# A change to a kernel

A Trainium2 kernel in raw Bass. Each change is traced through the code before it is run; then its result is given, and at the end why.

## The inputs

The reference program's inputs, by name, type and shape:

~~~text
x: float32 [4, 1024, 256]
ctx_768: float32 [4, 64, 192]
mask_BxS2_bk0: bool [4, 64]
L0_attn_W_charge: float32 [1, 256]
L0_attn_b_charge: float32 [1]
L0_attn_W_shell: float32 [64, 256]
L0_attn_b_shell: float32 [64]
L0_attn_omega: float32 [32, 64]
L0_attn_rff_bias: float32 [32]
L0_attn_W_combine: float32 [64, 320]
L0_attn_W_v: float32 [256, 256]
L0_attn_b_v: float32 [256]
L0_attn_W_out: float32 [256, 256]
L0_attn_b_out: float32 [256]
L0_attn_log_temp: float32 []
L0_xattn_W_q: float32 [256, 512]
L0_xattn_W_k: float32 [192, 512]
L0_xattn_W_v: float32 [192, 512]
L0_xattn_W_o: float32 [512, 256]
L0_xattn_b_o: float32 [256]
L0_ffn_Wr: float32 [256, 8]
L0_ffn_br: float32 [8]
L0_ffn_W1: float32 [8, 256, 1024]
L0_ffn_b1: float32 [8, 1024]
L0_ffn_W2: float32 [8, 1024, 256]
L0_ffn_b2: float32 [8, 256]
L1_attn_w_q: float32 [16, 64, 256]
L1_attn_w_k: float32 [16, 64, 256]
L1_attn_w_v: float32 [16, 64, 256]
L1_attn_w_o: float32 [256, 1024]
L1_xattn_Wq: float32 [256, 256]
L1_xattn_bq: float32 [256]
L1_xattn_Wkv: float32 [512, 192]
L1_xattn_bkv: float32 [512]
L1_xattn_Wo: float32 [256, 256]
L1_xattn_bo: float32 [256]
L1_ffn_w_gate: float32 [1024, 256]
L1_ffn_w_up: float32 [1024, 256]
L1_ffn_w_down: float32 [256, 1024]
~~~

## The kernel

This version passes the check below. Parts that the changes do not touch are left out, as marked.

~~~python
from contextlib import ExitStack
import math
import concourse.bass as bass
from concourse import mybir
P = 128
B, T, D = 4, 1024, 256
NT = T // P
DC = D // P
HALF = 512
CTX, CK = 192, 64
SHELL, RFF, ORDERS, COMB = 64, 32, 5, 64
FF = 1024
# ... lines 13 to 16 left out
SD = 64
HP = 8
NPH = 6
# ... lines 20 to 23 left out
TWO_PI_LO = 2.0 * math.pi - 6.28125
PI_BELOW = 3.1415925
EPS = 1e-5
# ... lines 27 to 32 stand in the diff
ALU = mybir.AluOpType
ACT = mybir.ActivationFunctionType
AX = mybir.AxisListType
def rows(ap):
    return ap.rearrange("(o n) -> o n", o=1).to_broadcast([P, ap.shape[0]])
def decoder_kernel(nc, a, out):
    ctx = ExitStack()
    with ctx:
        def sb(name, shape, dt=F32, stack=ctx):
            return stack.enter_context(nc.sbuf_tensor(name, shape, dt))
        def sem(name):
            return ctx.enter_context(nc.semaphore(name))
        xin = sb("xin", [P, NT, D])
        x = sb("x", [P, NT, D])
        xn = sb("xn", [P, NT, D])
        xTh = sb("xTh", [P, DC, T], F32R)
        xTl = sb("xTl", [P, DC, T], F32R)
        idf = sb("idf", [P, P])
# ... lines 51 to 88 left out
        wo = sb("wo", [P, HP, D])
# ... lines 90 to 93 left out
        st = sb("st", [P, NT, 6])
        ag = sb("ag", [P, NT, 2])
        rsd = sb("rsd", [P, NT])
        nv = sb("nv", [P, NT])
# ... lines 98 to 104 left out
        ps = ctx.enter_context(nc.psum_tensor("ps", [P, 8, HALF], F32))
# ... lines 106 to 117 left out
        A = arena([
# ... lines 119 to 136 left out
        M = arena([
# ... lines 138 to 141 left out
            ("m_h", [P, 2, HALF], F32),
            ("m_hh", [P, FC, HALF], F32R), ("m_hl", [P, FC, HALF], F32R)])
        L = arena([
# ... lines 145 to 151 stand in the diff
            ("g_t", [P, 2, D], F32), ("g_xq", [P, NT, D], BF16), ("g_xT", [P, DC, T], BF16),
            ("g_g", [P, 2, FF], F32), ("g_h", [P, 2, FF], F32), ("g_r", [P, 2, FF], F32), ("g_hq", [P, 2, FF], BF16),
            ("g_hT", [P, 2, FF], BF16), ("g_hm", [P, 2], F32), ("g_hs", [P, 2], F32), ("g_hi", [P, 2], F32)])
        s_w = sem("s_w")
        s_gc = sem("s_gc")
        s_sa = sem("s_sa")
        s_sv = sem("s_sv")
        s_sp = sem("s_sp")
        s_xin = sem("s_xin")
        s_ctx = sem("s_ctx")
        s_xu = sem("s_xu")
        s_xb = sem("s_xb")
        s_out = sem("s_out")
        s_used = sem("s_used")
        s_xn = sem("s_xn")
        s_tr = sem("s_tr")
        s_hi = sem("s_hi")
        s_lo = sem("s_lo")
        def mm3(pe, o, lh, ll, rh, rl, start, stop):
            pe.matmul(o, lh, rh, start=start, stop=False)
            pe.matmul(o, lh, rl, start=False, stop=False)
            return pe.matmul(o, ll, rh, start=False, stop=stop)
        def f32(ap):
            return ap.bitcast(F32)
        def rsqrt(v, dst, src):
            t1 = nt1[:, 0:src.shape[-1]]
            v.drain()
            v.tensor_scalar(dst.bitcast(I32), src.bitcast(I32), 1, None, ALU.logical_shift_right)
            v.drain()
            v.tensor_scalar(dst.bitcast(I32), dst.bitcast(I32), -1.0, 1597463007.0, ALU.mult, ALU.add)
            for _ in range(3):
                v.drain()
                v.tensor_tensor(t1, dst, dst, ALU.mult)
                v.drain()
                v.scalar_tensor_tensor(out=t1, in0=t1, scalar=-0.5, in1=src, op0=ALU.mult, op1=ALU.mult)
                v.drain()
# ... lines 188 to 210 stand in the diff
                pe.wait_ge(s_xn, b * (NPH * NT) + n * NT + 2 * g + 2)
                if g >= 2:
                    pe.wait_ge(s_lo, b * (NTR * NG) + n * NG + g - 1)
                bank = ps[:, 6 + g % 2, :]
# ... lines 215 to 244 stand in the diff
            return ps[:, 2 * (k % 2):2 * (k % 2) + 2, :].rearrange("p a b -> p (a b)")
        def pieces(i):
            n = i + 1
            return [(j0, min(n, j0 + 4), (j0 // 4 + i) % 2 == 0) for j0 in range(0, n, 4)]
        def count_pieces(bl, upto):
# ... lines 250 to 258 stand in the diff
                if k >= 2:
                    pe.wait_ge(at.s[at.free], base * n_bl + k - 1)
                s = banks_of(k)
                for c0 in range(0, n, HALF):
                    c1 = min(n, c0 + HALF)
                    lhs = q(h)[:, i * P:(i + 1) * P]
                    pe.matmul(s[:, c0:c1], lhs, k1(h)[:, c0:c1], start=True, stop=False)
# ... lines 266 to 309 stand in the diff
                s.wait_ge(at.s["max"], base * n_bl + k + 1)
                if k >= 2:
                    s.wait_ge(at.s["tp"], base * n_bl + k - 1)
                    s.wait_ge(at.s["rc"], base * n_bl + k - 1)
                ins = s.activation(at.pe_[:, k % 2, 0:n], src(k)[:, 0:n], ACT.Exp, bias=nmax[:, k % 2:k % 2 + 1],
# ... lines 315 to 320 stand in the diff
                        if k >= 2:
# ... lines 322 to 334 stand in the diff
                n = (i + 1) * P
                v.wait_ge(at.s["score"], base * n_bl + k + 1)
                if k >= 2:
                    v.wait_ge(at.s["exp"], base * n_bl + k - 1)
# ... lines 339 to 344 stand in the diff
                        if k >= 2:
                            v.wait_ge(at.s["pv"], base * n_bl + k - 1)
                        v.tensor_copy(at.pt_[:, k % 2, j0 * P:j1 * P], ps[:, 4 + j0 // 4, 0:(j1 - j0) * P]).then_inc(at.s["evv"], 1)
            def out_(k):
                v.wait_ge(at.s["exp"], base * n_bl + k + 1)
                v.reciprocal(rec[:, k % 2:k % 2 + 1], sums[:, k % 2:k % 2 + 1]).then_inc(at.s["rc"], 1)
                v.wait_ge(at.s["rc"], base * n_bl + k + 1)
# ... lines 352 to 368 stand in the diff
            for g in range(2):
                for t in range(4):
                    tok = slice((4 * g + t) * P, (4 * g + t + 1) * P)
                    o = ps[:, g, t * 66:(t + 1) * 66]
                    for c in range(DC):
                        last = mm3(pe, o, xTh[:, c, tok], xTl[:, c, tok], wsh_h[:, c, :], wsh_l[:, c, :], c == 0, c == DC - 1)
                last.then_inc(a_sem["sh"], 1)
            for g in range(4):
                if g >= 2:
                    pe.wait_ge(a_sem["va"], b * 4 + g - 1)
                for t in range(2):
                    tok = slice((2 * g + t) * P, (2 * g + t + 1) * P)
# ... lines 381 to 385 left out
            for g in range(2):
                for t in range(4):
                    last = pe.transpose(ps[:, 4 + g, t * P:(t + 1) * P], A["a_shn"][:, 4 * g + t, :], idf[:])
                last.then_inc(a_sem["st"], 1)
            pe.wait_ge(a_sem["stl"], b * 2 + 2)
            for g in range(2):
                cols = slice(g * HALF, (g + 1) * HALF)
# ... lines 393 to 395 left out
            pe.wait_ge(a_sem["va"], b * 4 + 4)
            for t in range(NT):
                tok = slice(t * P, (t + 1) * P)
                if t >= 2:
                    pe.wait_ge(a_sem["ya"], b * NT + t - 1)
                last = mm3(pe, ps[:, 2 + t % 2, 0:ORDERS * COMB], A["a_phh"][:, tok], A["a_phl"][:, tok], wc_h[:], wc_l[:], True, True)
                last.then_inc(a_sem["y"], 1)
            pe.wait_ge(a_sem["phd"], b + 1)
            for g in range(2):
                for t in range(4):
                    last = pe.transpose(ps[:, 4 + g, t * P:(t + 1) * P], A["a_phi"][:, 4 * g + t, :], idf[:])
# ... lines 407 to 413 stand in the diff
                s.copy(A["a_v"][:, 2 * g:2 * g + 2, :].rearrange("p t d -> p (t d)"), ps[:, 2 + g % 2, :]).then_inc(a_sem["va"], 1)
            s.wait_ge(a_sem["shv"], b * 2 + 2)
            s.activation(A["a_q"][:], A["a_sh"][:, :, 64], ACT.Tanh).then_inc(a_sem["q"], 1)
            for g in range(2):
                s.wait_ge(a_sem["st"], b * 2 + g + 1)
                s.copy(A["a_shTh"][:, g * HALF:(g + 1) * HALF], ps[0:SHELL, 4 + g, :]).then_inc(a_sem["sth"], 1)
# ... lines 420 to 422 left out
            s.activation(A["a_phs"][:], A["a_r"][:], ACT.Sin, bias=cosb[:], scale=coss[:]).then_inc(a_sem["sin"], 1)
            s.wait_ge(a_sem["sin"], b + 1)
            s.copy(A["a_phh"][:], A["a_phs"][:]).then_inc(a_sem["drop"], 1)
            for t in range(NT):
                s.wait_ge(a_sem["y"], b * NT + t + 1)
                s.copy(A["a_y"][:, t, :], ps[:, 2 + t % 2, 0:ORDERS * COMB]).then_inc(a_sem["ya"], 1)
            for g in range(2):
                cols = slice(g * HALF, (g + 1) * HALF)
                s.wait_ge(a_sem["pt"], b * 2 + g + 1)
                s.copy(A["a_k1"][:, cols], ps[:, 4 + g, :]).then_inc(a_sem["k1"], 1)
            s.wait_ge(a_sem["k1"], b * 2 + 2)
            s.copy(A["a_qs"][0:64, :], f32(A["a_k1"][0:64, :])).then_inc(a_sem["qs"], 1)
            att_a(s, AT0, bl0, b, lambda k: A["a_sm"][:, k % 2, :])
        def a_v(v, b):
# ... lines 437 to 451 left out
            for g in range(2):
                cols = slice(g * HALF, (g + 1) * HALF)
# ... lines 454 to 470 left out
            v.tensor_tensor(A["a_phl"][:], A["a_phs"][:], f32(A["a_phh"][:]), ALU.subtract).then_inc(a_sem["ph"], 1)
            v.wait_ge(a_sem["q"], b + 1)
            for m in range(ORDERS - 2, -1, -1):
                for t in range(NT):
                    if m == ORDERS - 2:
                        v.wait_ge(a_sem["ya"], b * NT + t + 1)
                    src = A["a_y"][:, t, (m + 1) * COMB:(m + 2) * COMB] if m == ORDERS - 2 else A["a_acc"][:, t, :]
                    dst = A["a_phi"][:, t, 0:COMB] if m == 0 else A["a_acc"][:, t, :]
                    v.scalar_tensor_tensor(out=dst, in0=src, scalar=A["a_q"][:, t:t + 1],
                                           in1=A["a_y"][:, t, m * COMB:(m + 1) * COMB], op0=ALU.mult, op1=ALU.add)
                v.drain()
            v.tensor_copy(A["a_phi"][:, :, COMB:2 * COMB], A["a_phi"][:, :, 0:COMB]).then_inc(a_sem["phd"], 1)
            for g in range(2):
                cols = slice(g * HALF, (g + 1) * HALF)
                v.wait_ge(a_sem["k1"], b * 2 + g + 1)
                v.tensor_tensor(A["a_k2"][:, cols], ps[:, 4 + g, :], f32(A["a_k1"][:, cols]), ALU.subtract)
# ... lines 487 to 489 left out
            def rows_scaled(k, i, n):
                v.tensor_tensor(A["a_sm"][:, k % 2, 0:n], banks_of(k)[:, 0:n], decay[:, T - n:T], ALU.mult).then_inc(AT0.s["soft"], 1)
                v.wait_ge(AT0.s["soft"], b * len(bl0) + k + 1)
# ... lines 493 to 500 stand in the diff
                self.hpc = P // hd
                self.nc_ = heads // self.hpc
                self.W = heads * CK
                self.nb = self.W // HALF
                self.pairs = heads // 2
                self.s = {k: sem(f"{name}_{k}") for k in
                          ("kv", "kvT", "bd", "m", "mh", "ml", "u", "uh", "ul", "br", "bh", "b2",
                           "sc", "mx", "sm", "ex", "su", "pn", "tp", "th", "tl", "pv")}
        C0 = Cross("x0", 1, XH0, XD0)
        C1 = Cross("x1", 4, XH1, XD1)
        def cross_w(cr):
            if cr is C0:
                return x0_wq, x0_wk, x0_wv, x0_wo, X["c_kB"], X["c_vB"], blk0
            return x1_wq, x1_wk, x1_wv, x1_wo, X["c_kC"], X["c_vC"], blk1
        def x_pe_prep(pe, cr, b):
            wq, wk, wv, wo, kB, vB, _ = cross_w(cr)
            q = cr.s
            pe.wait_ge(s_ctx, b * 48 + 48)
            pe.wait_ge(s_xu, b * (NPH * NT) + cr.n * NT)
# ... lines 520 to 544 left out
        def x_a_prep(s, cr, b):
# ... lines 546 to 548 left out
            src = ps[:, 2:2 + DC * cr.nb, :].rearrange("p (c n) w -> p c (n w)", c=DC)
# ... lines 550 to 556 left out
        def x_v_prep(v, cr, b):
            _, _, _, _, kB, vB, blk = cross_w(cr)
# ... lines 559 to 582 left out
            for dc in range(DC):
                src = ps[:, 2 + dc * cr.nb:2 + (dc + 1) * cr.nb, :].rearrange("p n w -> p (n w)")
# ... lines 585 to 606 left out
        def x_pe(pe, cr, b):
# ... lines 608 to 611 left out
            def score(t):
                tok = slice(t * P, (t + 1) * P)
                if t >= 2:
                    pe.wait_ge(q["sm"], b * NT + t - 1)
                for n in range(cr.nb):
                    cols = slice(n * HALF, (n + 1) * HALF)
# ... lines 618 to 625 left out
            def turn(t):
# ... lines 627 to 632 left out
            def pv(t):
# ... lines 634 to 637 left out
                for j in range(cr.pairs):
                    cols = slice(j * P, (j + 1) * P)
# ... lines 640 to 649 left out
        def x_a(s, cr, b):
            q = cr.s
            nb4 = cr.pairs // 4
            def exp(t):
                s.wait_ge(q["sm"], b * NT + t + 1)
                if t >= 2:
                    s.wait_ge(q["pn"], b * NT + t - 1)
                s.activation(X["c_pe"][:, t % 2, 0:cr.W], X["c_sm"][:, t % 2, 0:cr.W], ACT.Exp).then_inc(q["ex"], 1)
# ... lines 658 to 666 left out
        def x_v(v, cr, b):
            q = cr.s
            nb4 = cr.pairs // 4
            def soft(t):
                v.wait_ge(q["sc"], b * NT + t + 1)
                src = x_banks(cr, t).rearrange("p (h k) -> p h k", k=CK)
# ... lines 673 to 676 left out
                v.tensor_tensor(X["c_sm"][:, t % 2, 0:cr.W].rearrange("p (h k) -> p h k", k=CK), src,
                                X["c_mx"][:, t % 2, 0:cr.h].unsqueeze(2).to_broadcast([P, cr.h, CK]), ALU.subtract).then_inc(q["sm"], 1)
# ... lines 679 to 686 left out
            soft(1)
            sum_(0)
            for t in range(NT):
# ... lines 690 to 692 left out
                if t >= 2:
                    v.wait_ge(q["pv"], b * NT + t - 1)
                v.tensor_tensor(X["c_tl"][:, t % 2, 0:cr.W], ps[:, 4:4 + nb4, :].rearrange("p a w -> p (a w)"),
                                f32(X["c_th"][:, t % 2, 0:cr.W]), ALU.subtract).then_inc(q["tl"], 1)
                if t + 2 < NT:
                    soft(t + 2)
                if t == 0:
# ... lines 700 to 705 stand in the diff
            g.tensor_tensor(x[:], x[:], bias[:].unsqueeze(1).to_broadcast([P, NT, D]), ALU.add).then_inc(s_xb, 1)
            for t in range(NT):
                g.wait_ge(q["su"], b * NT + t + 1)
                if t >= 2:
                    g.wait_ge(q["tp"], b * NT + t - 1)
                g.tensor_tensor(X["c_pn"][:, t % 2, 0:cr.W].rearrange("p (h k) -> p h k", k=CK),
                                X["c_pe"][:, t % 2, 0:cr.W].rearrange("p (h k) -> p h k", k=CK),
                                X["c_re"][:, t % 2, 0:cr.h].unsqueeze(2).to_broadcast([P, cr.h, CK]), ALU.mult).then_inc(q["pn"], 1)
        m_sem = {k: sem(f"m_{k}") for k in
                 ("mean", "meanv", "sc", "idx", "w1", "w2", "w1h", "w1l", "w2h", "w2l", "up", "h", "hh", "hl", "dn", "seen")}
        def m_pe(pe, b):
            pe.wait_ge(s_xn, b * (NPH * NT) + 3 * NT)
            pe.wait_ge(s_xu, b * (NPH * NT) + 2 * NT)
# ... lines 719 to 729 left out
            for hf in range(2):
                cols = slice(hf * HALF, (hf + 1) * HALF)
# ... lines 732 to 743 left out
                for t in range(4):
# ... lines 745 to 748 left out
                    for f in range(FC):
                        tok = slice(t * P, (t + 1) * P)
# ... lines 751 to 764 left out
        def m_v(v, b):
# ... lines 766 to 775 left out
            v.tensor_tensor(M["m_w1l"][:], M["m_w1"][:], f32(M["m_w1h"][:]), ALU.subtract).then_inc(m_sem["w1l"], 1)
            v.wait_ge(m_sem["w2h"], b + 1)
            v.tensor_tensor(M["m_w2l"][:], M["m_w2"][:], f32(M["m_w2h"][:]), ALU.subtract).then_inc(m_sem["w2l"], 1)
            v.wait_ge(s_xb, b * 4 + 3)
            for n in range(2 * FC):
# ... lines 781 to 785 left out
                v.tensor_tensor(M["m_hl"][:, n % FC, :], M["m_h"][:, n % 2, :], f32(M["m_hh"][:, n % FC, :]), ALU.subtract).then_inc(m_sem["hl"], 1)
                if n % FC == FC - 1:
                    for t in range(4):
# ... lines 789 to 794 stand in the diff
            g.tensor_tensor(x[:], x[:], M["m_b2"][:].unsqueeze(1).to_broadcast([P, NT, D]), ALU.add).then_inc(s_xb, 1)
        def m_sp(sp, b):
            sp.wait_ge(m_sem["idx"], b + 1)
            sp.sem_inc(m_sem["seen"], 1)
            e = sp.value_load(M["m_idx"][0:1, 0:1], min_val=0, max_val=EXPERTS - 1)
            sp.dma_start(M["m_w1"][:], a["m_w1"][bass.ds(e, 1)].rearrange("o (c p) f -> p (o c) f", p=P)).then_inc(m_sem["w1"], 16)
# ... lines 801 to 884 stand in the diff
                    pe.wait_ge(s_xu, b * (NPH * NT) + 3 * NT + t - 1)
                for c in range(HP):
                    last = pe.matmul(ps[:, 6 + t % 2, 0:D], L["l_oT"][:, c, tok], wo[:, c, :], start=c == 0, stop=c == HP - 1)
                last.then_inc(l_sem["wo"], 1)
        def l_v_end(v, b):
# ... lines 890 to 895 stand in the diff
        def g_pe(pe, b):
            for g in range(2):
                pe.wait_ge(g_sem["xq"], b * NT + 4 * g + 4)
                o = psb(6 + g)
                for c in range(DC):
                    for t in range(4):
                        last = pe.transpose(o[:, c * HALF + t * P:c * HALF + (t + 1) * P], G["g_xq"][:, 4 * g + t, c * P:(c + 1) * P], idb[:])
                last.then_inc(g_sem["tp"], 1)
            pe.wait_ge(g_sem["xT"], b * 2 + 2)
            def updown(t):
                tok = slice(t * P, (t + 1) * P)
# ... lines 907 to 932 left out
        def g_v(v, b):
# ... lines 934 to 948 left out
            def hidden(t):
# ... lines 950 to 953 left out
                hm, hs, hi = G["g_hm"][:, t % 2:t % 2 + 1], G["g_hs"][:, t % 2:t % 2 + 1], G["g_hi"][:, t % 2:t % 2 + 1]
# ... lines 955 to 972 left out
        def g_a(s, b):
            for g in range(2):
                s.wait_ge(g_sem["tp"], b * 2 + g + 1)
                s.copy(G["g_xT"][:, :, g * HALF:(g + 1) * HALF], psb(6 + g).rearrange("p (c w) -> p c w", c=DC)).then_inc(g_sem["xT"], 1)
            def silu(t):
# ... lines 978 to 980 left out
                s.activation(G["g_g"][:, t % 2, :], ps[:, 0:2, :].rearrange("p a w -> p (a w)"), ACT.Silu,
                             scale=G["g_ig"][:, t:t + 1]).then_inc(g_sem["si"], 1)
# ... lines 983 to 1055 left out
        def setup_v(v):
# ... lines 1057 to 1059 left out
            scale = math.sqrt(2.0 / (2 * RFF)) * math.sqrt(math.exp(-0.5))
# ... lines 1061 to 1096 left out
            v.tensor_tensor(bvo[:], ps[:, 2, 0:D], S["s_bo"][:], ALU.add).then_inc(s_sv, 1)
# ... lines 1098 to 1108 left out
        @block.sync
        def _(sp):
            for dst, src in loads:
# ... lines 1112 to 1117 stand in the diff
                sp.dma_start(ctxT[:, 0, :], a["ctxT"][bass.ds(b, 1), 0:P].rearrange("o c k -> (o c) k")).then_inc(s_ctx, 16)
                sp.dma_start(ctxT[0:64, 1, :], a["ctxT"][bass.ds(b, 1), P:CTX].rearrange("o c k -> (o c) k")).then_inc(s_ctx, 16)
                sp.dma_start(mrow4[:], a["mask"][bass.ds(b, 1)]).then_inc(s_ctx, 16)
                m_sp(sp, b)
                with sp.Fori(0, HP) as hp:
                    sp.wait_ge(s_xu, b * (NPH * NT) + 3 * NT)
# ... lines 1124 to 1129 stand in the diff
            setup_g(g)
            g.wait_ge(s_sv, SV)
            g.sem_inc(s_out, 16)
            with g.Fori(0, B) as b:
                g.wait_ge(s_out, b * 16 + 16)
                g.wait_ge(s_xn, b * (NPH * NT) + NT)
# ... lines 1136 to 1141 stand in the diff
            setup_a(s)
            s.wait_ge(s_sv, SV)
            with s.Fori(0, B) as b:
                ln_a(s, b, 0)
                a_a(s, b)
                x_a_prep(s, C0, b)
                ln_a(s, b, 1)
# ... lines 1149 to 1156 stand in the diff
                g_a(s, b)
                s.wait_ge(s_xu, b * (NPH * NT) + NPH * NT)
                s.dma_start(out[bass.ds(b, 1)].rearrange("o (t p) d -> p (o t) d", p=P), x[:]).then_inc(s_out, 16)
        @block.vector
        def _(v):
            setup_v(v)
            with v.Fori(0, B) as b:
                ln_v(v, b, 0, xin)
# ... lines 1165 to 1185 stand in the diff
            setup_pe(pe)
            pe.wait_ge(s_sv, SV)
            with pe.Fori(0, B) as b:
                ln_pe(pe, b, 0)
                a_pe(pe, b)
                x_pe_prep(pe, C0, b)
                ln_pe(pe, b, 1)
# ... lines 1193 to 1201 stand in the diff
                x_pe(pe, C1, b)
                g_pe(pe, b)
def kernel(**inputs):
# ... lines 1205 to 1260 left out
~~~

## The check

Each version is built for the chip and then run in the instruction-level simulator with its race detector on. The run must end, and the outputs must be finite and agree with the reference within bounds. A version can fail by a data race, a semaphore race, a deadlock, NaN or inf, wrong values, a read of memory that it has not written, or a refusal by the build. The simulator fills memory that was never written with NaN and refuses most reads of bytes that still belong to an earlier tile.

## Change 1, to the kernel above

~~~diff
--- before.py
+++ after.py
@@ -27,6 +27,7 @@
 F32 = mybir.dt.float32
 F32R = mybir.dt.float32r
 BF16 = mybir.dt.bfloat16
+F16 = mybir.dt.float16
 I32 = mybir.dt.int32
 U32 = mybir.dt.uint32
 U8 = mybir.dt.uint8
@@ -145,7 +146,8 @@
             ("l_w", [P, 3, DC, P], F32), ("l_wh", [P, 3, DC, P], F32R), ("l_wl", [P, 3, DC, P], F32R),
             ("l_q0", [P, T], F32R), ("l_q1", [P, T], F32R),
             ("l_k10", [P, T], F32R), ("l_k11", [P, T], F32R), ("l_k20", [P, T], F32R), ("l_k21", [P, T], F32R),
-            ("l_v", [P, NT, P], F32), ("l_pe", [P, 2, T], F32), ("l_pt", [P, 2, T], F32), ("l_o", [P, NT, P], F32),
+            ("l_v", [P, 3, NT, P], BF16), ("l_vr", [P, NT, P], F32),
+            ("l_pe", [P, 2, T], F32), ("l_pt", [P, 2, 2, T], F16), ("l_o", [P, NT, P], F32),
             ("l_oT", [P, HP, T], F32)])
         G = arena([
             ("g_amx", [P, NT], F32), ("g_s", [P, NT], F32), ("g_inv", [P, NT], F32), ("g_ig", [P, NT], F32), ("g_iu", [P, NT], F32),
@@ -188,23 +190,32 @@
                 v.scalar_tensor_tensor(out=dst, in0=t1, scalar=1.5, in1=dst, op0=ALU.add, op1=ALU.mult)
             v.drain()
         NG = NT // 2
-        def ln_v(v, b, n, src):
-            for t in range(NT):
-                if n == 0:
-                    if t == 0:
-                        v.wait_ge(s_xin, b * 16 + 16)
-                else:
-                    v.wait_ge(s_xu, b * (NPH * NT) + (n - 1) * NT + t + 1)
-                v.bn_stats(st[:, t, :], src[:, t, :])
-            v.drain()
-            for t in range(NT):
+        def ln_order(n):
+            return list(range(NT - 1, -1, -1)) if n == 1 else list(range(NT))
+        def ln_step(v, b, n, src, k):
+            order = ln_order(n)
+            if n == 0:
+                if k == 0:
+                    v.wait_ge(s_xin, b * 16 + 16)
+            else:
+                v.wait_ge(s_xu, b * (NPH * NT) + (n - 1) * NT + k + 1)
+            v.bn_stats(st[:, order[k], :], src[:, order[k], :])
+            if k % 4 < 3:
+                return
+            four = order[k - 3:k + 1]
+            lo = min(four)
+            v.drain()
+            for t in four:
                 v.bn_aggr(ag[:, t, :], st[:, t, :])
             v.drain()
-            v.tensor_scalar(nv[:], ag[:, :, 1], EPS, None, ALU.add)
-            rsqrt(v, rsd[:], nv[:])
-            for t in range(NT):
+            v.tensor_scalar(nv[:, lo:lo + 4], ag[:, lo:lo + 4, 1], EPS, None, ALU.add)
+            rsqrt(v, rsd[:, lo:lo + 4], nv[:, lo:lo + 4])
+            for t in four:
                 v.tensor_scalar(xn[:, t, :], src[:, t, :], ag[:, t, 0:1], rsd[:, t:t + 1],
                                 ALU.subtract, ALU.mult).then_inc(s_xn, 1)
+        def ln_v(v, b, n, src):
+            for k in range(NT):
+                ln_step(v, b, n, src, k)
         NTR = NPH - 1
         def ln_pe(pe, b, n):
             for g in range(NG):
@@ -215,30 +226,33 @@
                 for c in range(DC):
                     for t in range(2):
                         o = bank[:, c * 256 + t * P:c * 256 + (t + 1) * P]
-                        last = pe.transpose(o, xn[:, 2 * g + t, c * P:(c + 1) * P], idf[:])
+                        tile = min(ln_order(n)[2 * g:2 * g + 2]) + t
+                        last = pe.transpose(o, xn[:, tile, c * P:(c + 1) * P], idf[:])
                 last.then_inc(s_tr, 1)
-        def ln_group(g):
+        def ln_group(n, g):
             bank = ps[:, 6 + g % 2, :].rearrange("p (c t) -> p c t", c=DC)
-            cols = slice(g * 256, (g + 1) * 256)
+            first = min(ln_order(n)[2 * g:2 * g + 2])
+            cols = slice(first * P, (first + 2) * P)
             return bank, cols
         def ln_a(s, b, n):
             for g in range(NG):
-                bank, cols = ln_group(g)
+                bank, cols = ln_group(n, g)
                 s.wait_ge(s_tr, b * (NTR * NG) + n * NG + g + 1)
                 s.copy(xTh[:, :, cols], bank).then_inc(s_hi, 1)
         def ln_lo(v, b, n):
             for g in range(NG):
-                bank, cols = ln_group(g)
+                bank, cols = ln_group(n, g)
                 v.wait_ge(s_hi, b * (NTR * NG) + n * NG + g + 1)
                 v.tensor_tensor(xTl[:, :, cols], bank, f32(xTh[:, :, cols]), ALU.subtract).then_inc(s_lo, 1)
         def ln_done(b, n):
             return b * (NTR * NG) + n * NG + NG
         class Attention:
-            def __init__(self, name, width, probs, probsT, free):
+            def __init__(self, name, width, probs, probsT, free, split):
                 self.w = width
                 self.pe_, self.pt_ = probs, probsT
                 self.free = free
-                self.s = {k: sem(f"{name}_{k}") for k in ("score", "soft", "max", "exp", "tp", "eva", "evv", "pv", "o", "rc")}
+                self.split = split
+                self.s = {k: sem(f"{name}_{k}") for k in ("score", "soft", "max", "exp", "tp", "eva", "evv", "pv", "o", "rc", "p1", "p2")}
         def blocks(heads):
             return [(h, i) for h in range(heads) for i in range(NT - 1, -1, -1)]
         def banks_of(k):
@@ -250,9 +264,12 @@
             act = sum(1 for _, i in bl[:upto] for p_ in pieces(i) if p_[2])
             vec = sum(1 for _, i in bl[:upto] for p_ in pieces(i) if not p_[2])
             return act, vec
-        def att_pe(pe, at, bl, base, q, k1, k2, val, ocol, extra=None, extra_at=-1):
+        def att_pe(pe, at, bl, base, q, k1, k2, val, hooks={}):
             n_bl = len(bl)
             n_act, n_vec = count_pieces(bl, n_bl)
+            def hook(name, k):
+                if (name, k) in hooks:
+                    hooks[name, k]()
             def score(k):
                 h, i = bl[k]
                 n = (i + 1) * P
@@ -266,44 +283,52 @@
                     last = pe.matmul(s[:, c0:c1], lhs, k2(h)[:, c0:c1], start=False, stop=c1 < n)
                 last = pe.matmul(s[:, n - P:n], idb[:], causal[:], start=False, stop=True)
                 last.then_inc(at.s["score"], 1)
+            def copied(k):
+                if at.split:
+                    pe.wait_ge(at.s["p2"], base * n_bl + k)
+                    return
+                a, v = count_pieces(bl, k)
+                if a:
+                    pe.wait_ge(at.s["eva"], base * n_act + a)
+                if v:
+                    pe.wait_ge(at.s["evv"], base * n_vec + v)
             def turn(k):
                 h, i = bl[k]
                 pe.wait_ge(at.s["exp"], base * n_bl + k + 1)
-                a0, v0 = count_pieces(bl, k)
                 if k >= 1:
-                    if a0:
-                        pe.wait_ge(at.s["eva"], base * n_act + a0)
-                    if v0:
-                        pe.wait_ge(at.s["evv"], base * n_vec + v0)
+                    copied(k)
                 for j in range(i + 1):
                     o = ps[:, 4 + j // 4, (j % 4) * P:(j % 4 + 1) * P]
                     last = pe.transpose(o, at.pe_[:, k % 2, j * P:(j + 1) * P], idf[:])
                 last.then_inc(at.s["tp"], 1)
             def pv(k):
                 h, i = bl[k]
-                a1, v1 = count_pieces(bl, k + 1)
-                if a1:
-                    pe.wait_ge(at.s["eva"], base * n_act + a1)
-                if v1:
-                    pe.wait_ge(at.s["evv"], base * n_vec + v1)
+                copied(k + 1)
                 if k >= 2:
                     pe.wait_ge(at.s["o"], base * n_bl + k - 1)
                 o = ps[:, 6 + k % 2, 0:at.w]
                 for j in range(i + 1):
-                    last = pe.matmul(o, at.pt_[:, k % 2, j * P:(j + 1) * P], val(h, j), start=j == 0, stop=j == i)
+                    cols = slice(j * P, (j + 1) * P)
+                    if at.split:
+                        parts = [(0, 0), (0, 1), (0, 2), (1, 0), (1, 1)]
+                        for n, (pp, vv) in enumerate(parts):
+                            last = pe.matmul(o, at.pt_[:, k % 2, pp, cols], val(h, j, vv), start=j == 0 and n == 0,
+                                             stop=j == i and n == len(parts) - 1)
+                    else:
+                        last = pe.matmul(o, at.pt_[:, k % 2, cols], val(h, j), start=j == 0, stop=j == i)
                 last.then_inc(at.s["pv"], 1)
             score(0)
             score(1)
-            if extra is not None:
-                extra()
             for k in range(n_bl):
+                hook("turn", k)
                 turn(k)
                 if k + 2 < n_bl:
                     score(k + 2)
+                hook("pv", k)
                 pv(k)
-        def att_a(s, at, bl, base, src):
+                hook("end", k)
+        def att_a(s, at, bl, base, src, hooks={}):
             n_bl = len(bl)
-            n_act, n_vec = count_pieces(bl, n_bl)
             def exp(k):
                 h, i = bl[k]
                 n = (i + 1) * P
@@ -315,6 +340,13 @@
                                    accum_out=sums[:, k % 2:k % 2 + 1])
                 ins.then_inc(at.s["exp"], 1)
             def copy_out(k):
+                n = (bl[k][1] + 1) * P
+                if at.split:
+                    s.wait_ge(at.s["tp"], base * n_bl + k + 1)
+                    if k >= 2:
+                        s.wait_ge(at.s["pv"], base * n_bl + k - 1)
+                    s.copy(at.pt_[:, k % 2, 0, 0:n], turned(n)).then_inc(at.s["p1"], 1)
+                    return
                 for j0, j1, mine in pieces(bl[k][1]):
                     if mine:
                         s.wait_ge(at.s["tp"], base * n_bl + k + 1)
@@ -322,13 +354,16 @@
                             s.wait_ge(at.s["pv"], base * n_bl + k - 1)
                         s.copy(at.pt_[:, k % 2, j0 * P:j1 * P], ps[:, 4 + j0 // 4, 0:(j1 - j0) * P]).then_inc(at.s["eva"], 1)
             exp(0)
-            if n_bl > 1:
-                exp(1)
+            exp(1)
             for k in range(n_bl):
                 copy_out(k)
                 if k + 2 < n_bl:
                     exp(k + 2)
-        def att_v(v, at, bl, base, scale_rows, finish, soft_on_max):
+                if k in hooks:
+                    hooks[k]()
+        def turned(n):
+            return ps[:, 4:6, :].rearrange("p a w -> p (a w)")[:, 0:n]
+        def att_v(v, at, bl, base, scale_rows, finish, hooks={}):
             n_bl = len(bl)
             def maximum(k):
                 h, i = bl[k]
@@ -339,6 +374,13 @@
                 src = scale_rows(k, i, n)
                 v.tensor_reduce(nmax[:, k % 2:k % 2 + 1], src, AX.X, ALU.max, negate=True).then_inc(at.s["max"], 1)
             def copy_out(k):
+                n = (bl[k][1] + 1) * P
+                if at.split:
+                    v.wait_ge(at.s["p1"], base * n_bl + k + 1)
+                    if k >= 2:
+                        v.wait_ge(at.s["pv"], base * n_bl + k - 1)
+                    v.tensor_tensor(at.pt_[:, k % 2, 1, 0:n], turned(n), at.pt_[:, k % 2, 0, 0:n], ALU.subtract).then_inc(at.s["p2"], 1)
+                    return
                 for j0, j1, mine in pieces(bl[k][1]):
                     if not mine:
                         v.wait_ge(at.s["tp"], base * n_bl + k + 1)
@@ -352,17 +394,18 @@
                 v.wait_ge(at.s["pv"], base * n_bl + k + 1)
                 finish(k, bl[k][0], bl[k][1], ps[:, 6 + k % 2, 0:at.w], rec[:, k % 2:k % 2 + 1]).then_inc(at.s["o"], 1)
             maximum(0)
-            if n_bl > 1:
-                maximum(1)
+            maximum(1)
             for k in range(n_bl):
                 copy_out(k)
                 if k + 2 < n_bl:
                     maximum(k + 2)
                 out_(k)
+                if k in hooks:
+                    hooks[k]()
         a_sem = {k: sem(f"a_{k}") for k in
                  ("sh", "shv", "q", "shn", "st", "sth", "stl", "pr", "u", "ab", "sin", "ph", "y", "ya", "v", "va", "phi", "phd",
                   "pt", "k1", "k2", "qs", "drop")}
-        AT0 = Attention("at0", D, A["a_pe"], A["a_pt"], "soft")
+        AT0 = Attention("at0", D, A["a_pe"], A["a_pt"], "soft", False)
         bl0 = blocks(1)
         def a_pe(pe, b):
             pe.wait_ge(s_lo, ln_done(b, 0))
@@ -407,7 +450,7 @@
                 last.then_inc(a_sem["pt"], 1)
             pe.wait_ge(a_sem["qs"], b * 2 + 2)
             att_pe(pe, AT0, bl0, b, lambda h: A["a_qs"], lambda h: A["a_k1"], lambda h: A["a_k2"],
-                   lambda h, j: A["a_v"][:, j, :], None)
+                   lambda h, j: A["a_v"][:, j, :])
         def a_a(s, b):
             for g in range(4):
                 s.wait_ge(a_sem["v"], b * 4 + g + 1)
@@ -493,8 +536,9 @@
                 return A["a_sm"][:, k % 2, 0:n]
             def finish(k, h, i, o, r):
                 v.scalar_tensor_tensor(out=x[:, i, :], in0=o, scalar=r, in1=x[:, i, :], op0=ALU.mult, op1=ALU.add).then_inc(s_xu, 1)
-                return v.engine_nop() if False else v.drain()
-            att_v(v, AT0, bl0, b, rows_scaled, finish, False)
+                return v.drain()
+            att_v(v, AT0, bl0, b, rows_scaled, finish,
+                  hooks={k: (lambda k=k: ln_step(v, b, 1, x, k)) for k in range(NT)})
         class Cross:
             def __init__(self, name, n, heads, hd):
                 self.n, self.h, self.hd = n, heads, hd
@@ -700,6 +744,7 @@
                     v.wait_ge(s_xb, b * 4 + (2 if cr is C0 else 4))
                 v.wait_ge(q["pv"], b * NT + t + 1)
                 v.tensor_tensor(x[:, t, :], x[:, t, :], ps[:, 6 + t % 2, 0:D], ALU.add).then_inc(s_xu, 1)
+                ln_step(v, b, cr.n + 1, x, t)
         def x_g(g, cr, b, bias):
             q = cr.s
             g.wait_ge(s_xn, b * (NPH * NT) + (cr.n + 1) * NT)
@@ -789,6 +834,7 @@
                         k = n // FC * 4 + t
                         v.wait_ge(m_sem["dn"], b * NT + k + 1)
                         v.tensor_tensor(x[:, k, :], x[:, k, :], ps[:, 4 + k % 2, 0:D], ALU.add).then_inc(s_xu, 1)
+                        ln_step(v, b, 3, x, k)
         def m_g(g, b):
             g.wait_ge(s_xn, b * (NPH * NT) + 3 * NT)
             g.wait_ge(m_sem["w1"], b * 48 + 48)
@@ -801,84 +847,158 @@
             sp.dma_start(M["m_b1"][:], a["m_b1"][bass.ds(e, 1)].rearrange("o p f -> p (o f)")).then_inc(m_sem["w1"], 16)
             sp.dma_start(M["m_b2"][:], a["m_b2"][bass.ds(e, 1)].to_broadcast([P, D])).then_inc(m_sem["w1"], 16)
             sp.dma_start(M["m_w2"][:], a["m_w2"][bass.ds(e, 1)].rearrange("o (c p) f -> p (o c) f", p=P)).then_inc(m_sem["w2"], 16)
-        AT1 = Attention("at1", SD, L["l_pe"], L["l_pt"], "exp")
+        AT1 = Attention("at1", SD, L["l_pe"], L["l_pt"], "exp", True)
         bl1 = blocks(2)
-        l_sem = {k: sem(f"l_{k}") for k in ("w", "wh", "wl", "qk", "hi", "lo", "v", "va", "ot", "oh", "wo")}
+        l_sem = {k: sem(f"l_{k}") for k in ("w", "wh", "wl", "q", "k", "qh", "kh", "ql", "kl", "dup", "v", "va", "vr", "v2", "v3", "ot", "oh", "wo")}
         LQ = [L["l_q0"], L["l_q1"]]
         LK1 = [L["l_k10"], L["l_k11"]]
         LK2 = [L["l_k20"], L["l_k21"]]
-        def l_pe_body(pe, it):
-            pe.wait_ge(l_sem["wl"], it + 2)
-            for m in range(2):
-                for hf in range(2):
-                    cols = slice(hf * HALF, (hf + 1) * HALF)
-                    for c in range(DC):
-                        last = mm3(pe, ps[:, 2 * m + hf, :], L["l_wh"][:, m, c, :], L["l_wl"][:, m, c, :], xTh[:, c, cols], xTl[:, c, cols],
-                                   c == 0, c == DC - 1)
-                last.then_inc(l_sem["qk"], 1)
-            def values():
-                for g in range(2):
-                    for t in range(4):
-                        tok = slice((4 * g + t) * P, (4 * g + t + 1) * P)
-                        for c in range(DC):
-                            last = mm3(pe, ps[:, 4 + g, t * P:(t + 1) * P], xTh[:, c, tok], xTl[:, c, tok], L["l_wh"][:, 2, c, :],
-                                       L["l_wl"][:, 2, c, :], c == 0, c == DC - 1)
-                    last.then_inc(l_sem["v"], 1)
-                pe.wait_ge(l_sem["va"], it * 2 + 2)
-            pe.wait_ge(l_sem["lo"], it * 6 + 6)
+        NB1 = len(bl1)
+        def own(h):
+            return (slice(0, 64), slice(64, 128)) if h == 0 else (slice(64, 128), slice(0, 64))
+        def qk_banks(m):
+            return ps[:, 0:2, :] if m == 0 else ps[:, 2:4, :]
+        def wide(ap):
+            return ap.rearrange("p (a w) -> p a w", a=2)
+        def l_proj(pe, n, m, b):
+            for hf in range(2):
+                cols = slice(hf * HALF, (hf + 1) * HALF)
+                for c in range(DC):
+                    last = mm3(pe, qk_banks(m)[:, hf, :], L["l_wh"][:, m, c, :], L["l_wl"][:, m, c, :], xTh[:, c, cols], xTl[:, c, cols],
+                               c == 0, c == DC - 1)
+            last.then_inc(l_sem["q" if m == 0 else "k"], 1)
+        def l_values(pe, g):
+            for t in range(4):
+                tok = slice((4 * g + t) * P, (4 * g + t + 1) * P)
+                for c in range(DC):
+                    last = mm3(pe, ps[:, 5 - g, t * P:(t + 1) * P], xTh[:, c, tok], xTl[:, c, tok], L["l_wh"][:, 2, c, :],
+                               L["l_wl"][:, 2, c, :], c == 0, c == DC - 1)
+            last.then_inc(l_sem["v"], 1)
+        def l_w_a(s, n):
+            s.wait_ge(l_sem["w"], n * 16 + 16)
+            s.copy(L["l_wh"][:], L["l_w"][:]).then_inc(l_sem["wh"], 1)
+        def l_w_v(v, n):
+            v.wait_ge(l_sem["wh"], n + 1)
+            v.tensor_tensor(L["l_wl"][:], L["l_w"][:], f32(L["l_wh"][:]), ALU.subtract).then_inc(l_sem["wl"], 1)
+        def l_q_a(s, n):
+            s.wait_ge(l_sem["q"], n + 1)
+            for h in range(2):
+                mine, _ = own(h)
+                s.activation(wide(LQ[h][mine, :]), qk_banks(0)[mine], ACT.Copy, scale=0.125).then_inc(l_sem["qh"], 1)
+        def l_k_a(s, n):
+            s.wait_ge(l_sem["k"], n + 1)
+            for h in range(2):
+                mine, _ = own(h)
+                s.copy(wide(LK1[h][mine, :]), qk_banks(1)[mine]).then_inc(l_sem["kh"], 1)
+        def l_q_v(v, n):
+            for h in range(2):
+                mine, other = own(h)
+                v.wait_ge(l_sem["qh"], n * 2 + h + 1)
+                v.scalar_tensor_tensor(out=wide(LQ[h][other, :]), in0=qk_banks(0)[mine], scalar=0.125, in1=wide(f32(LQ[h][mine, :])),
+                                       op0=ALU.mult, op1=ALU.subtract).then_inc(l_sem["ql"], 1)
+        def l_k_v(v, n):
+            for h in range(2):
+                mine, _ = own(h)
+                v.wait_ge(l_sem["kh"], n * 2 + h + 1)
+                v.tensor_tensor(wide(LK2[h][mine, :]), qk_banks(1)[mine], wide(f32(LK1[h][mine, :])), ALU.subtract).then_inc(l_sem["kl"], 1)
+        def l_k_sp(sp, n):
+            for h in range(2):
+                mine, other = own(h)
+                sp.wait_ge(l_sem["kl"], n * 2 + h + 1)
+                sp.dma_start(f32(LK1[h][other, :]), f32(LK1[h][mine, :])).then_inc(l_sem["dup"], 16)
+                sp.dma_start(f32(LK2[h][other, :]), f32(LK2[h][mine, :])).then_inc(l_sem["dup"], 16)
+        def l_v_a(s, n, pair_before):
+            for g in range(2):
+                s.wait_ge(l_sem["v"], n * 2 + g + 1)
+                if pair_before is not None:
+                    s.wait_ge(AT1.s["pv"], pair_before)
+                s.copy(L["l_v"][:, 0, 4 * g:4 * g + 4, :].rearrange("p t d -> p (t d)"), ps[:, 5 - g, :]).then_inc(l_sem["va"], 1)
+        def l_v_v(v, n):
+            for g in range(2):
+                t4 = slice(4 * g, 4 * g + 4)
+                v.wait_ge(l_sem["va"], n * 2 + g + 1)
+                v.tensor_tensor(L["l_vr"][:, t4, :].rearrange("p t d -> p (t d)"), ps[:, 5 - g, :],
+                                L["l_v"][:, 0, t4, :].rearrange("p t d -> p (t d)"), ALU.subtract).then_inc(l_sem["vr"], 1)
+                v.wait_ge(l_sem["vr"], n * 2 + g + 1)
+                v.tensor_copy(L["l_v"][:, 1, t4, :], L["l_vr"][:, t4, :]).then_inc(l_sem["v2"], 1)
+        def l_v_g(g_, n):
+            for g in range(2):
+                t4 = slice(4 * g, 4 * g + 4)
+                g_.wait_ge(l_sem["v2"], n * 2 + g + 1)
+                g_.tensor_tensor(L["l_v"][:, 2, t4, :], L["l_vr"][:, t4, :], L["l_v"][:, 1, t4, :], ALU.subtract).then_inc(l_sem["v3"], 1)
+        def l_pe_first(pe, b):
+            n = b * HP
+            pe.wait_ge(s_lo, ln_done(b, 3))
+            pe.wait_ge(l_sem["wl"], n + 2)
+            l_proj(pe, n, 0, b)
+            l_proj(pe, n, 1, b)
+            l_values(pe, 0)
+            l_values(pe, 1)
+        def l_pe_body(pe, it, b, more):
+            pe.wait_ge(l_sem["ql"], it * 2 + 2)
+            pe.wait_ge(l_sem["dup"], it * 64 + 64)
+            def before_turn():
+                pe.wait_ge(l_sem["vr"], it * 2 + 2)
+            def before_pv():
+                pe.wait_ge(l_sem["v3"], it * 2 + 2)
+            def before_pv0():
+                before_pv()
+                pe.wait_ge(l_sem["oh"], it * 2 + 2)
+            def next_qk():
+                pe.wait_ge(l_sem["wl"], it + 3)
+                pe.wait_ge(AT1.s["exp"], it * NB1 + NB1 - 1)
+                l_proj(pe, it + 1, 0, b)
+                pe.wait_ge(AT1.s["exp"], it * NB1 + NB1)
+                l_proj(pe, it + 1, 1, b)
+            hooks = {("turn", 0): before_turn, ("pv", 0): before_pv0}
+            if more:
+                hooks["end", NB1 - 3] = next_qk
+                hooks["pv", NB1 - 2] = lambda: l_values(pe, 0)
             att_pe(pe, AT1, bl1, it, lambda h: LQ[h], lambda h: LK1[h], lambda h: LK2[h],
-                   lambda h, j: L["l_v"][:, j, h * SD:(h + 1) * SD], None, extra=values)
-            pe.wait_ge(AT1.s["o"], (it + 1) * len(bl1))
+                   lambda h, j, part: L["l_v"][:, part, j, h * SD:(h + 1) * SD], hooks)
+            if more:
+                l_values(pe, 1)
+            pe.wait_ge(AT1.s["o"], it * NB1 + NB1)
             for g in range(2):
                 for t in range(4):
-                    last = pe.transpose(ps[:, 4 + g, t * P:(t + 1) * P], L["l_o"][:, 4 * g + t, :], idf[:])
+                    last = pe.transpose(ps[:, 6 + g, t * P:(t + 1) * P], L["l_o"][:, 4 * g + t, :], idf[:])
                 last.then_inc(l_sem["ot"], 1)
-            pe.wait_ge(l_sem["oh"], it * 2 + 2)
-        def l_a_body(s, it, hp):
-            s.wait_ge(l_sem["w"], it * 16 + 16)
-            s.copy(L["l_wh"][:], L["l_w"][:]).then_inc(l_sem["wh"], 1)
-            for m in range(2):
-                src = ps[:, 2 * m:2 * m + 2, :].rearrange("p a w -> p (a w)")
-                s.wait_ge(l_sem["qk"], it * 2 + m + 1)
-                for h in range(2):
-                    hr = src[h * SD:(h + 1) * SD, :]
-                    if m == 0:
-                        s.activation(LQ[h][0:64, :], hr, ACT.Copy, scale=0.125).then_inc(l_sem["hi"], 1)
-                    else:
-                        s.copy(LK1[h][0:64, :], hr).then_inc(l_sem["hi"], 1)
-                        s.copy(LK1[h][64:128, :], hr).then_inc(l_sem["hi"], 1)
-            for g in range(2):
-                s.wait_ge(l_sem["v"], it * 2 + g + 1)
-                s.copy(L["l_v"][:, 4 * g:4 * g + 4, :].rearrange("p t d -> p (t d)"), ps[:, 4 + g, :]).then_inc(l_sem["va"], 1)
-            att_a(s, AT1, bl1, it, lambda k: banks_of(k))
+        def l_a_first(s, b):
+            n = b * HP
+            l_w_a(s, n)
+            l_q_a(s, n)
+            l_k_a(s, n)
+            l_v_a(s, n, None)
+        def l_a_body(s, it, hp, more):
+            hooks = {}
+            if more:
+                hooks = {5: lambda: l_w_a(s, it + 1), NB1 - 3: lambda: l_q_a(s, it + 1), NB1 - 2: lambda: l_k_a(s, it + 1)}
+            att_a(s, AT1, bl1, it, banks_of, hooks)
+            if more:
+                l_v_a(s, it + 1, it * NB1 + NB1)
             for g in range(2):
                 s.wait_ge(l_sem["ot"], it * 2 + g + 1)
                 s.copy(L["l_oT"][:, bass.ds(hp, 1), g * HALF:(g + 1) * HALF].rearrange("p o w -> p (o w)"),
-                       ps[:, 4 + g, :]).then_inc(l_sem["oh"], 1)
-        def l_v_body(v, it, hp):
-            v.wait_ge(l_sem["wh"], it + 1)
-            v.tensor_tensor(L["l_wl"][:], L["l_w"][:], f32(L["l_wh"][:]), ALU.subtract).then_inc(l_sem["wl"], 1)
-            n = 0
-            for m in range(2):
-                src = ps[:, 2 * m:2 * m + 2, :].rearrange("p a w -> p (a w)")
-                for h in range(2):
-                    hr = src[h * SD:(h + 1) * SD, :]
-                    if m == 0:
-                        n += 1
-                        v.wait_ge(l_sem["hi"], it * 6 + n)
-                        v.scalar_tensor_tensor(out=LQ[h][64:128, :], in0=hr, scalar=0.125, in1=f32(LQ[h][0:64, :]),
-                                               op0=ALU.mult, op1=ALU.subtract).then_inc(l_sem["lo"], 1)
-                    else:
-                        n += 2
-                        v.wait_ge(l_sem["hi"], it * 6 + n)
-                        v.tensor_tensor(LK2[h][0:64, :], hr, f32(LK1[h][0:64, :]), ALU.subtract).then_inc(l_sem["lo"], 1)
-                        v.tensor_tensor(LK2[h][64:128, :], hr, f32(LK1[h][64:128, :]), ALU.subtract).then_inc(l_sem["lo"], 1)
+                       ps[:, 6 + g, :]).then_inc(l_sem["oh"], 1)
+        def l_v_first(v, b):
+            n = b * HP
+            l_w_v(v, n)
+            l_q_v(v, n)
+            l_k_v(v, n)
+            l_v_v(v, n)
+        def l_v_body(v, it, more):
             def plain(k, i, n_):
                 return banks_of(k)[:, 0:n_]
             def finish(k, h, i, o, r):
                 return v.tensor_scalar(L["l_o"][:, i, h * SD:(h + 1) * SD], o, r, None, ALU.mult)
-            att_v(v, AT1, bl1, it, plain, finish, True)
+            hooks = {}
+            if more:
+                hooks = {5: lambda: l_w_v(v, it + 1), NB1 - 3: lambda: l_q_v(v, it + 1), NB1 - 2: lambda: l_k_v(v, it + 1)}
+            att_v(v, AT1, bl1, it, plain, finish, hooks)
+            if more:
+                l_v_v(v, it + 1)
         def l_pe_end(pe, b):
+            pe.wait_ge(l_sem["oh"], b * 2 * HP + 2 * HP + 2)
             for t in range(NT):
                 tok = slice(t * P, (t + 1) * P)
                 if t >= 2:
@@ -890,6 +1010,7 @@
             for t in range(NT):
                 v.wait_ge(l_sem["wo"], b * NT + t + 1)
                 v.tensor_tensor(x[:, t, :], x[:, t, :], ps[:, 6 + t % 2, 0:D], ALU.add).then_inc(s_xu, 1)
+                ln_step(v, b, 4, x, t)
         g_sem = {k: sem(f"g_{k}") for k in ("xq", "tp", "xT", "gt", "up", "si", "gh", "h", "hq", "ht", "hT", "dn")}
         def psb(bank):
             return ps[:, bank, :].bitcast(BF16)
@@ -1112,6 +1233,7 @@
                 sp.dma_start(dst, src).then_inc(s_w, 16)
             sp.sem_inc(s_used, 1)
             sp.sem_inc(l_sem["wl"], 1)
+            sp.sem_inc(l_sem["oh"], 2)
             with sp.Fori(0, B) as b:
                 sp.wait_ge(s_used, b + 1)
                 sp.dma_start(xin[:], a["x"][bass.ds(b, 1)].rearrange("o (t p) d -> p (o t) d", p=P)).then_inc(s_xin, 16)
@@ -1124,6 +1246,7 @@
                     it = b * HP + hp
                     sp.wait_ge(l_sem["wl"], it + 1)
                     sp.dma_start(L["l_w"][:], a["l_w"][bass.ds(hp, 1)].rearrange("o p m c e -> p (o m) c e")).then_inc(l_sem["w"], 16)
+                    l_k_sp(sp, it)
             sp.wait_ge(s_out, 16 * B + 16)
         @block.gpsimd
         def _(g):
@@ -1136,6 +1259,8 @@
                 g.tensor_tensor(x[:], xin[:], bvo[:].unsqueeze(1).to_broadcast([P, NT, D]), ALU.add).then_inc(s_xb, 1)
                 x_g(g, C0, b, x0_bo)
                 m_g(g, b)
+                with g.Fori(0, HP) as hp:
+                    l_v_g(g, b * HP + hp)
                 x_g(g, C1, b, x1_bo)
         @block.scalar
         def _(s):
@@ -1149,8 +1274,10 @@
                 x_a(s, C0, b)
                 m_a(s, b)
                 ln_a(s, b, 3)
-                with s.Fori(0, HP) as hp:
-                    l_a_body(s, b * HP + hp, hp)
+                l_a_first(s, b)
+                with s.Fori(0, HP - 1) as hp:
+                    l_a_body(s, b * HP + hp, hp, True)
+                l_a_body(s, b * HP + HP - 1, HP - 1, False)
                 x_a_prep(s, C1, b)
                 ln_a(s, b, 4)
                 x_a(s, C1, b)
@@ -1165,21 +1292,18 @@
                 ln_lo(v, b, 0)
                 a_v(v, b)
                 x_v_prep(v, C0, b)
-                ln_v(v, b, 1, x)
                 ln_lo(v, b, 1)
                 x_v(v, C0, b)
-                ln_v(v, b, 2, x)
                 m_v(v, b)
-                ln_v(v, b, 3, x)
                 ln_lo(v, b, 3)
-                with v.Fori(0, HP) as hp:
-                    l_v_body(v, b * HP + hp, hp)
+                l_v_first(v, b)
+                with v.Fori(0, HP - 1) as hp:
+                    l_v_body(v, b * HP + hp, True)
+                l_v_body(v, b * HP + HP - 1, False)
                 l_v_end(v, b)
                 x_v_prep(v, C1, b)
-                ln_v(v, b, 4, x)
                 ln_lo(v, b, 4)
                 x_v(v, C1, b)
-                ln_v(v, b, 5, x)
                 g_v(v, b)
         @block.tensor
         def _(pe):
@@ -1193,9 +1317,10 @@
                 x_pe(pe, C0, b)
                 m_pe(pe, b)
                 ln_pe(pe, b, 3)
-                with pe.Fori(0, HP) as hp:
-                    pe.wait_ge(s_lo, ln_done(b, 3))
-                    l_pe_body(pe, b * HP + hp)
+                l_pe_first(pe, b)
+                with pe.Fori(0, HP - 1) as hp:
+                    l_pe_body(pe, b * HP + hp, b, True)
+                l_pe_body(pe, b * HP + HP - 1, b, False)
                 l_pe_end(pe, b)
                 x_pe_prep(pe, C1, b)
                 ln_pe(pe, b, 4)
~~~

### Trace

1. Hunks in order.
 - F16 is added. L: `l_v` becomes three BF16 parts, `l_vr` is new, `l_pt` becomes [P,2,2,T] F16.
 - `ln_v` is split into `ln_step`, normalising four tiles at once; n == 1 runs in reverse order. `ln_pe`, `ln_group`, `ln_a` and `ln_lo` follow that order.
 - `Attention` gets `split`, `p1`, `p2`; `att_pe`, `att_a`, `att_v` get hooks, `copied`, `turned`.
 - LN 1 to 5 are fused into the loops that update `x`.
 - The L phase is pipelined: new semaphores q, k, qh, kh, ql, kl, dup, vr, v2, v3; the next pair's projections use banks 0-3, its values banks 5 and 4, the output transposes banks 6 and 7.
 - SP copies the K halves, GpSimd computes V part 2, `oh` starts at 2, and each engine peels first and last trips.

2. LN order. Block k of `bl0` finishes tile 7-k. `ln_step(v, b, 1, x, k)` waits `s_xu` for k+1 and reads `order[k]` = 7-k. After k=3, tiles 7..4 get `xn` and four increments; PE g=0 waits NT+2 and reads tiles 6,7; the middle g=2 waits NT+6 and reads 2,3; g=3 reads 0,1. Columns use the same minimum. `rsqrt` gets four-wide slices; the drains stand before `bn_aggr`, before `nv`, and inside `rsqrt`. Consistent.

3. Do early `xn` writes overtake readers of the former `xn`? `ln_lo(v, b, 1)` precedes `x_v` on VectorE, and its `s_hi` wait follows the PE transposes. For n=3 the first increments come at m's k=3, after the projections made from LN 2 for the first half of the tokens. GpSimd rewrites `x` only after `s_xn` reaches (n+1)*NT, so no tile is still being normalised. This closes.

4. What did late `s_xn` protect? Before, `ln_v(v, b, 1, x)` stood after `x_v_prep`, so `ln_pe(1)` wrote banks 6 and 7 after VectorE's preparation. Now those increments come during AT0, and g=0,1 have no `s_lo` wait. PE still runs `x_pe_prep` first, which waits for all `s_xu`, so the attention outputs in 6/7 are read. The printed preparation reads start at bank 2: `ps[:, 2:2 + DC * cr.nb, :]`. Two score buffers in banks 0-3 allow nb at most 2, so that range ends at bank 5. Whether other preparation results sit in 6/7 is in left-out lines. The printed part shows no conflict; a residual risk stays here, and for n=4.

5. First L trip, it=0. SP loads `l_w` after `s_xu` 24 and `wl` 1. ACT makes wh 1, VectorE wl 2, PE waits n+2 = 2. Projections fill banks 0/1 and 2/3, values 5 and 4. qh reaches 2, ql 2, kh 2, kl 2, and four DMAs bring dup to 64. The body waits ql 2 and dup 64, so scores overwrite banks 0-3 only after both engines read them. `before_turn` waits vr 2, protecting banks 4/5. `before_pv0` waits v3 2 and oh 2, which the initial increment meets.

6. Are the operands right? For h=0 hi q is rows 0:64, lo q 64:128; for h=1 reversed. The DMAs copy k hi and k lo to the other half, so both score matmuls cover hi and lo q. The DMAs are f32 to f32, so no cast on SP. GpSimd's `l_v_g` touches SBUF only. VectorE ops have at most one PSUM input, and SBUF outputs may be F16/BF16. The PV matmul pairs F16 with BF16; the Trainium skill does not say that the two 16-bit formats must match. Five products keep P to two fp16 parts and V to three bf16 parts; the omitted (1,2) term is negligible.

7. Hook at k=13 of 16. PE has issued score(15), then waits wl it+3 and exp it*16+15, so score 14 in banks 0/1 is consumed; projection 0 goes there. exp it*16+16 frees banks 2/3 for projection 1. Could this cycle? ACT issues exp(15) before hook 13. It needs max 16 and rc 14: VectorE performs maximum(15), then out_(13), whose pv 14 PE issued before the hook. No cycle. q increments after score(15), and the Trainium skill's TensorE page says matmuls complete in program order, so rewriting LQ is safe. K writes wait on the later k; the DMA waits on kl.

8. Hook pv 14: `l_values(pe, 0)` writes bank 5. Its last attention use was k=11 (i=4), and turn(14) waited p2 for blocks through 13. Blocks 14 and 15 read bank 4 only. `l_values(pe, 1)` takes bank 4 after `copied(16)`. ACT overwrites `l_v` part 0 after pv it*16+16; `va` orders VectorE behind it, and PE's earlier v3 wait covers GpSimd's reads. The next turn(0) waits vr. Closed.

9. Weights. Hook 5 rewrites `l_wh` for it+1; `l_v_a` for the current pair waited v at it*2+2, so its values matmuls are finished. The DMA into `l_w` waits wl it+2, after both readers. SP's order, load then `l_k_sp(it)` then load it+1, gives w before hook 5. Last trip it=7: trip 6 prepared it; `more` is false; SP and GpSimd run eight trips. Next batch starts n=8 with wl 10 required, reached after nine products plus the seed.

10. Banks 6/7: output transposes wait o it*16+16, the next pv(0) waits oh it*2+2, and `l_pe_end` waits b*16+18. `l_o` is rewritten only after later pv matmuls, hence after the transposes. dup ends each trip complete before new DMAs start, so its increments do not mix.

11. Split copies. ACT's p1(k) waits tp k+1 and pv k-1; VectorE's p2 waits p1, subtracts from the same banks, and turn(k+1) waits p2 k+1. ACT and VectorE never read those banks together. In l_q the two engines may share banks 0/1 but on rows 0:64 and 64:128, different quadrants.

12. Names and space. `l_vr` and every `l_v` part are written before PV. Semaphores total about 152. L grows 2048+4096 = 6144 bytes to 97280; the full SBUF total cannot be formed from the printed lines.

13. Weighing: no printed line yields a fault. The riskiest new access is the next pair's projection into banks 0-3 beneath running attention, closed by `pe.wait_ge(AT1.s["exp"], it * NB1 + NB1 - 1)` and its successor. Residual doubts are banks 6/7 during cross preparation, mixed 16-bit operands, and F32R data duplicated through an f32 view. The forecast is a pass.

Verdict before the run: it passes the check (chance of passing: 69 in 100).

### Result

The version passed the check.

## Why change 1 passed

A near version was refused by the build:

~~~text
ValueError: only gpsimd can initiate dmas that cast (dtypes that differ, or float32r to float32r), but attempted to cast in_=AP(tensor=SBTensorHandle(name='l_k10', shape=VecI64([128, 1024]), dtype=dt.float32r, base_partition=0, manual_sbuf_range=None, manual_base_name=None, donated_from=None), offset=0, ap=[[1024, 64], [1, 1024]], const_val=None, runtime_checks=(), dep_tracking_offset=None) to out=AP(tensor=SBTensorHandle(name='l_k10', shape=VecI64([128, 1024]), dtype=dt.float32r, base_partition=0, manual_sbuf_range=None, manual_base_name=None, donated_from=None), offset=65536, ap=[[1024, 64], [1, 1024]], const_val=None, runtime_checks=(), dep_tracking_offset=None)
[cut]
~~~

From that version to this one:

~~~diff
--- before.py
+++ after.py
@@ -858,5 +858,5 @@
             return (slice(0, 64), slice(64, 128)) if h == 0 else (slice(64, 128), slice(0, 64))
         def qk_banks(m):
-            return ps[:, 1:4:2, :] if m == 0 else ps[:, 0:3:2, :]
+            return ps[:, 0:2, :] if m == 0 else ps[:, 2:4, :]
         def wide(ap):
             return ap.rearrange("p (a w) -> p a w", a=2)
@@ -906,6 +906,6 @@
                 mine, other = own(h)
                 sp.wait_ge(l_sem["kl"], n * 2 + h + 1)
-                sp.dma_start(LK1[h][other, :], LK1[h][mine, :]).then_inc(l_sem["dup"], 16)
-                sp.dma_start(LK2[h][other, :], LK2[h][mine, :]).then_inc(l_sem["dup"], 16)
+                sp.dma_start(f32(LK1[h][other, :]), f32(LK1[h][mine, :])).then_inc(l_sem["dup"], 16)
+                sp.dma_start(f32(LK2[h][other, :]), f32(LK2[h][mine, :])).then_inc(l_sem["dup"], 16)
         def l_v_a(s, n, pair_before):
             for g in range(2):
@@ -947,4 +947,5 @@
             def next_qk():
                 pe.wait_ge(l_sem["wl"], it + 3)
+                pe.wait_ge(AT1.s["exp"], it * NB1 + NB1 - 1)
                 l_proj(pe, it + 1, 0, b)
                 pe.wait_ge(AT1.s["exp"], it * NB1 + NB1)
~~~

The change makes SP copy each head's K halves into the opposite 64 partitions. That is the easiest place to break, because `LK1` and `LK2` are declared F32R. The passing code wraps both sides: `sp.dma_start(f32(LK1[h][other, :]), f32(LK1[h][mine, :]))`, and does the same for `LK2`. Source and destination are then float32, so the transfer is a plain copy that SP may issue.

The near version passed bare `LK1[h][other, :]` and `LK1[h][mine, :]`. The build named exactly this pair: `l_k10`, out at offset 65536 (64 rows of 1024), in at offset 0, both float32r. The deciding rule is in the message, "only gpsimd can initiate dmas that cast (dtypes that differ, or float32r to float32r)". The Trainium skill's DMA page agrees: a float32r source is read as float32, so a float32r destination always casts, and casting belongs to GpSimd.

The copied values are ready because SP waits on `kl`, which follows ScalarE's `kh`. PE then waits `pe.wait_ge(l_sem["dup"], it * 64 + 64)`: four DMAs of 16 in each trip, all complete before the scores read the duplicated rows. Trip 7 needs 512 in batch 0. The near version without that view was not run beyond the build.

The trace in hindsight. The forecast was right. Step 6 decided it with "The DMAs are f32 to f32, so no cast on SP"; step 5's `dup` 64 recounts correctly.

Step 1 is false in "each engine peels first and last trips": only PE, ScalarE and VectorE do, while SP and GpSimd keep one loop of `HP` trips, as step 9 says. Step 10 is false in "the next pv(0) waits oh it*2+2": that is the current trip's wait. The next trip's is it*2+4, the seed of 2 plus two increments for each of it+1 trips.

Step 3's "after the projections made from LN 2" and step 4's bank range for the cross preparation rested on left-out lines. The pass settles, for the build and simulator, step 13's doubts about mixed 16-bit operands, the f32 view of F32R data, and banks 6/7; it settles nothing about the chip.

To carry over. When a change adds a DMA between F32R tiles on SP, check the dtype on both sides: float32r to float32r counts as a cast that only GpSimd may issue, while float32 views of both sides make it a plain copy.
